# A change to a kernel

A Trainium2 kernel in raw Bass. Each change is traced through the code before it is run; then its result is given, and at the end why.

## The inputs

The reference program's inputs, by name, type and shape:

~~~text
x: float32 [16, 100, 256]
ctx_768: float32 [16, 361, 192]
L0_xattn_Wq: float32 [256, 256]
L0_xattn_bq: float32 [256]
L0_xattn_Wk: float32 [192, 256]
L0_xattn_bk: float32 [256]
L0_xattn_Wv: float32 [192, 256]
L0_xattn_bv: float32 [256]
L0_xattn_Wo: float32 [256, 256]
L0_xattn_bo: float32 [256]
L0_ffn_router_w: float32 [256, 8]
L0_ffn_w1: float32 [8, 256, 1024]
L0_ffn_b1: float32 [8, 1024]
L0_ffn_w2: float32 [8, 1024, 256]
L0_ffn_b2: float32 [8, 256]
L0_ffn_sw1: float32 [256, 1024]
L0_ffn_sb1: float32 [1024]
L0_ffn_sw2: float32 [1024, 256]
L0_ffn_sb2: float32 [256]
L1_xattn_W_d2v: float32 [256, 192]
L1_xattn_b_d2v: float32 [256]
L1_xattn_W_img: float32 [256, 256]
L1_xattn_b_img: float32 [256]
L1_xattn_W_txt: float32 [256, 256]
L1_xattn_b_txt: float32 [256]
L1_xattn_W_att0: float32 [128, 256]
L1_xattn_b_att0: float32 [128]
L1_xattn_W_att1: float32 [128, 256]
L1_xattn_b_att1: float32 [128]
L1_xattn_W_f1: float32 [1024, 512]
L1_xattn_b_f1: float32 [1024]
L1_xattn_W_f2: float32 [256, 1024]
L1_xattn_b_f2: float32 [256]
L1_ffn_wf: float32 [256, 256]
L1_ffn_uf: float32 [256, 256]
L1_ffn_bf: float32 [256]
L1_ffn_wi: float32 [256, 256]
L1_ffn_ui: float32 [256, 256]
L1_ffn_bi: float32 [256]
L1_ffn_wc: float32 [256, 256]
L1_ffn_uc: float32 [256, 256]
L1_ffn_bc: float32 [256]
L1_ffn_wo: float32 [256, 256]
L1_ffn_uo: float32 [256, 256]
L1_ffn_bo: float32 [256]
L1_ffn_in_c: float32 [256]
~~~

## The kernel

This version passes the check below. Parts that the changes do not touch are left out, as marked.

~~~python
import struct
from contextlib import ExitStack
import concourse.bass as bass
from concourse import mybir
F32 = mybir.dt.float32
BF16 = mybir.dt.bfloat16
F16 = mybir.dt.float16
I32 = mybir.dt.int32
ALU = mybir.AluOpType
ACT = mybir.ActivationFunctionType
AX = mybir.AxisListType
RMAX = bass.bass_isa.ReduceOp.max
B, T, C = 16, 100, 256
NTOK = B * T
KV, CK = 361, 192
CC = C // 128
# ... lines 17 to 26 left out
CAP = -(-2 * 5 * NTOK // (4 * E))
# ... lines 28 to 39 left out
def build(nc, a, out):
    ctx = ExitStack()
    with ctx:
        def sb(name, shape, dt=F32):
            return ctx.enter_context(nc.sbuf_tensor(name, shape, dt))
        def sem(name):
            return ctx.enter_context(nc.semaphore(name))
        ps = ctx.enter_context(nc.psum_tensor("ps", [128, 8, 512], F32))
        bank = [ps[:, n, :] for n in range(8)]
        x = sb("x", [T, B, C])
        xn = sb("xn", [T, B, C])
        xnT = sb("xnT", [128, CC, NTOK])
        xh, xl = (xnT[:, n, :].bitcast(F16).rearrange("p (c n) -> p c n", c=CC) for n in range(2))
        const = sb("const", [128, NCONST])
        ident = const[:, C_IDENT:C_IDENT + 128]
        ones_row = const[0:1, C_ONES:C_ONES + 128]
        stats = sb("stats", [T, B, 6])
        meanvar = sb("meanvar", [T, B, 2])
        vareps = sb("vareps", [T, B])
        stddev = sb("stddev", [T, B])
        rstd = sb("rstd", [T, B])
# ... lines 61 to 63 left out
        def col(name):
            return cols[:, COLS[name][0]:COLS[name][0] + COLS[name][1] // 128]
# ... lines 66 to 71 left out
        ln_var, ln_std, ln_xn, ln_tr, ln_hi, ln_ev = (sem(f"ln_{n}") for n in ("var", "std", "xn", "tr", "hi", "ev"))
# ... lines 73 to 78 left out
        oscale = sb("oscale", [128, 8])
        pmax = sb("pmax", [128, 64])
# ... lines 81 to 85 left out
        D2V, IMG, TXT, ATT, F1, F2 = 0, 1, 2, 3, 5, 6
        w_q = [sb(f"wq_{name}", [rows_, k, n], F16) for name, rows_, k, n in WEIGHTS]
        GATES = ["c", "f", "i"]
        class Steps:
            def __init__(self, s):
                self.s, self.n = s, 0
            def inc(self, ins):
                self.n += 1
                ins.then_inc(self.s, 1)
            def sync(self, eng):
                eng.wait_ge(self.s, self.n)
        vs = Steps(vchain)
        def open_stats(v, g):
# ... lines 99 to 101 left out
            vs.inc(i)
            vs.sync(v)
            for b in range(LB * g, LB * (g + 1)):
                i = v.bn_aggr(meanvar[:, b, :], stats[:, b, :])
            i.then_inc(ln_var, 1)
        def open_std(s, g):
            of = slice(LB * g, LB * (g + 1))
            s.wait_ge(ln_var, g + 1)
            s.activation(stddev[:, of], meanvar[:, of, 1], ACT.Sqrt, bias=eps_col[:, :]).then_inc(ln_std, 1)
        def open_norm(v, g):
            of = slice(LB * g, LB * (g + 1))
            v.wait_ge(ln_std, g + 1)
            vs.inc(v.reciprocal(rstd[:, of], stddev[:, of]))
            vs.sync(v)
            for b in range(LB * g, LB * (g + 1)):
                v.tensor_scalar(xn[:, b, :], x[:, b, :], meanvar[:, b, 0:1], rstd[:, b:b + 1],
                                ALU.subtract, ALU.mult).then_inc(ln_xn, 1)
# ... lines 119 to 124 left out
        def open_shift(v, g):
            of = slice(LB * g, LB * (g + 1))
            v.wait_ge(ln_std, g + 1)
            vs.inc(v.reciprocal(rstd[:, of], stddev[:, of]))
            vs.sync(v)
            v.scalar_tensor_tensor(vareps[:, of], meanvar[:, of, 0], -1.0, rstd[:, of], ALU.mult, ALU.mult
                                   ).then_inc(ln_rec, 1)
        def open_norm_scalar(s, g):
            s.wait_ge(ln_rec, g - 1)
            for b in range(LB * g, LB * (g + 1)):
                s.activation(xn[:, b, :], x[:, b, :], ACT.Identity, scale=rstd[:, b:b + 1], bias=vareps[:, b:b + 1]
                             ).then_inc(ln_xn, 1)
        def open_turn(pe, g):
            for n in range(2 * g, 2 * g + 2):
                pe.wait_ge(ln_xn, 2 * n + 2)
                if n >= 4:
                    pe.wait_ge(ln_ev, n - 1)
                elif n >= 2:
                    pe.wait_ge(v_ev, n - 1)
                for c in range(CC):
                    for b in range(2):
                        o = (c * 2 + b) * T
                        i = pe.transpose(open_bank(n)[:, o:o + T], xn[:, 2 * n + b, c * 128:(c + 1) * 128],
                                         ident[0:T, 0:T])
                i.then_inc(ln_tr, 1)
        def open_high(s, g):
            for n in range(2 * g, 2 * g + 2):
                s.wait_ge(ln_tr, n + 1)
                s.copy(ln_out(xh, n), ln_bank(n)).then_inc(ln_hi, 1)
        def open_low(v, g):
            for n in range(2 * g, 2 * g + 2):
                v.wait_ge(ln_hi, n + 1)
                v.tensor_tensor(ln_out(xl, n), ln_bank(n), ln_out(xh, n), ALU.subtract).then_inc(ln_ev, 1)
# ... lines 158 to 163 left out
        def ln_tensor(pe, k):
            for n in range(B // 2):
                pe.wait_ge(ln_xn, k * B + 2 * n + 2)
                for c in range(CC):
                    for b in range(2):
                        o = (c * 2 + b) * T
                        i = pe.transpose(bank[n][:, o:o + T], xn[:, 2 * n + b, c * 128:(c + 1) * 128],
                                         ident[0:T, 0:T])
                i.then_inc(ln_tr, 1)
# ... lines 173 to 175 left out
        NG, GT = 4, NTOK // 4
        NB = NG + E
        x_d = nc.dram_tensor("tokens", (1 + NTOK, C), F32, kind="Internal").ap()
# ... lines 179 to 188 left out
        bv_col = col("L0_xattn_bv_heads")
# ... lines 190 to 226 left out
        even_b = [(ctx_raw[0:T, :, :, :].rearrange("p a c k -> p (a c k)") if n == 3 else
                   xnT[0:T, :, :].rearrange("p c n -> p (c n)"))
# ... lines 229 to 278 left out
        def split_weight(v, name):
# ... lines 280 to 282 left out
            else:
                v.wait_ge(w_in[name], 16)
                vs.inc(v.tensor_scalar(hi, src, WS, None, ALU.mult))
                vs.sync(v)
            if name in ("Wq", "Wk"):
                for n in range(2 * CC):
                    i = v.scalar_tensor_tensor(lo[:, n, :, :], src[:, n, :, :], WS, hi[:, n, :, :], ALU.mult,
                                               ALU.subtract)
            else:
                i = v.scalar_tensor_tensor(lo, src, WS, hi, ALU.mult, ALU.subtract)
# ... lines 293 to 316 left out
        def k_gpsimd(g, b, c):
            g.wait_ge(k_h, 2 * b + c + 1)
            g.tensor_tensor(kp[:, 1, c, 0:KV], k32[c][:, :], kp[:, 0, c, 0:KV], ALU.subtract).then_inc(k_l, 1)
# ... lines 320 to 343 left out
        def q_gpsimd(g, b):
# ... lines 345 to 349 left out
            g.tensor_tensor(qp[:, 1, :, :], q32[:, :, :], qp[:, 0, :, :], ALU.subtract).then_inc(q_l, 1)
# ... lines 351 to 402 left out
        def m_tensor(pe, b, half):
            pe.wait_ge(m_c, 2 * b + half + 1)
            pe.transpose(MT_, m32c[:, :], ident[0:T, 0:T]).then_inc(m_mm, 1)
# ... lines 406 to 409 left out
        def m_low(v, b, half):
            v.wait_ge(m_h, 2 * b + half + 1)
            v.tensor_tensor(mT[:, half, 1, :], MT_, mT[:, half, 0, :], ALU.subtract).then_inc(m_l, 1)
# ... lines 413 to 426 left out
        def s_vector(v, b, p, i, at):
            v.wait_ge(s_mm, NP * b + i + 1)
            v.tensor_reduce(m32[p][:, 2 * i:2 * i + 2], ps[0:T, at:at + 2, 0:KV], AX.X, ALU.max).then_inc(m_max, 1)
# ... lines 430 to 476 left out
        def inv_vector(v, b):
            v.wait_ge(den_dma, 32 * b + 16)
            v.reciprocal(inv[:, :], den[:, :]).then_inc(o_r, 1)
# ... lines 480 to 501 left out
        def y_vector(v, b):
            v.wait_ge(y_mm0, b + 1)
            xb = x[:, bass.ds(b, 1), :].rearrange("p o c -> p (o c)")
            v.tensor_tensor(xb, UB_[0:T, 0:C], xb, ALU.add).then_inc(y_x, 1)
# ... lines 506 to 516 left out
        def c_gpsimd(g, b, p, c):
            g.wait_ge(c_h, 2 * b + c + 1)
            g.tensor_tensor(ctxp[p][1][:, c, :], ctx_f32[p][:, c, :], ctxp[p][0][:, c, :], ALU.subtract).then_inc(c_l, 1)
# ... lines 520 to 523 left out
        def a_tensor(pe, b, t, p):
            q = 1 - p
            for i in range(NP):
                if is_first(b) and i == 0:
                    pe.wait_ge(m_max, NP)
                    pe.wait_ge(floor_in, 16)
                    pe.wait_ge(ln_ev, B // 2)
# ... lines 531 to 689 left out
        def last_vector(v, b):
# ... lines 691 to 695 left out
            for k in range(HG):
                n = slice(k * T, (k + 1) * T)
                v.reciprocal(rden[:, n], bank[0][:, n]).then_inc(o_r, 1)
# ... lines 699 to 736 left out
        def guard_row_vector(v):
            v.wait_ge(yb_mm, 4)
            v.scalar_tensor_tensor(even_row[:, :], UB_[0:B, 0:C], 1.0 / (KV), ybias_b[0:B, :], ALU.mult, ALU.add
# ... lines 740 to 748 left out
        def guard_flag_vector(v, i):
            if i == 0:
                v.wait_ge(k_32, 2 * B)
                v.wait_ge(q_32, B)
                vs.inc(v.tensor_scalar(guard_z[:, :], qk_sum[:, :, :].rearrange("p a b -> p (a b)"), 0.0, None,
                                       ALU.mult))
                vs.sync(v)
                v.tensor_reduce(guard[:, 0:1], guard_z[:, :], AX.X, ALU.add).then_inc(yb_ev, 1)
            if i == 3:
                v.wait_ge(yb_ev, 6)
                vs.inc(v.tensor_scalar(guard[0:T, 2:3], guard[0:T, 1:2], 0.0, None, ALU.is_equal))
                vs.sync(v)
                v.tensor_scalar(guard[0:T, 3:4], guard[0:T, 2:3], -1.0, 1.0, ALU.mult, ALU.add).then_inc(yb_ev, 1)
# ... lines 762 to 771 left out
        def guard_even_gpsimd(g, n):
            g.wait_ge(x_in[n], 48)
            wait(g, sel_in, 80 + n)
            part = xn[:, LB * n:LB * (n + 1), :]
            g.tensor_tensor(part, part, even_b[n], ALU.add).then_inc(sel_in, 1)
        def guard_select(v, n):
# ... lines 778 to 781 left out
            vs.inc(v.copy_predicated(x[:, of, :].rearrange("p b c -> p (b c)"),
                                     guard[0:T, 3:4].bitcast(I32).broadcast_to((T, LB * C)),
                                     xn[:, of, :].rearrange("p b c -> p (b c)")))
        def mid_stats(v, g):
# ... lines 786 to 789 left out
            vs.inc(i)
            vs.sync(v)
            for b in of:
                i = v.bn_aggr(meanvar[:, b, :], stats[:, b, :])
            if g % 2:
                i.then_inc(ln_var, 1)
        def mid_std(s, half):
            of = slice(half * B // 2, (half + 1) * B // 2)
            s.wait_ge(ln_var, LG + half + 1)
            s.activation(stddev[:, of], meanvar[:, of, 1], ACT.Sqrt, bias=eps_col[:, :]).then_inc(ln_std, 1)
        def mid_rstd(v, half):
            of = slice(half * B // 2, (half + 1) * B // 2)
            v.wait_ge(ln_std, LG + half + 1)
            vs.inc(v.reciprocal(rstd[:, of], stddev[:, of]))
        def mid_norm(v, g):
            vs.sync(v)
            for b in range(LB * g, LB * (g + 1)):
                v.tensor_scalar(xn[:, b, :], x[:, b, :], meanvar[:, b, 0:1], rstd[:, b:b + 1],
                                ALU.subtract, ALU.mult).then_inc(ln_xn, 1)
        def mid_turn(pe, g):
            for n in range(2 * g, 2 * g + 2):
                pe.wait_ge(ln_xn, B + 2 * n + 2)
                for c in range(CC):
                    for b in range(2):
                        o = (c * 2 + b) * T
                        i = pe.transpose(bank[n][:, o:o + T], xn[:, 2 * n + b, c * 128:(c + 1) * 128],
                                         ident[0:T, 0:T])
                i.then_inc(ln_tr, 1)
        def mid_copy(s, g):
            for n in range(2 * g, 2 * g + 2):
                s.wait_ge(ln_tr, B // 2 + n + 1)
                s.copy(xnT[:, :, n * 2 * T:(n + 1) * 2 * T].rearrange("p c (b t) -> p c b t", b=2),
                       bank[n][:, 0:4 * T].rearrange("p (c b t) -> p c b t", c=CC, b=2)).then_inc(ln_ev, 1)
# ... lines 823 to 841 left out
        NX = CC * NTOK // C
        pick_x = xnT[0:T, :, :].rearrange("p c n -> p (c n)")
        pick_more = sr("pick_more", [T, B - NX, C])
        def pick(n, b):
            if n == 0:
                return xn[:, b, :]
# ... lines 848 to 885 left out
        def route_tensor(pe, lo, hi):
            pe.wait_ge(wb_in, 16 * 3)
            pe.wait_ge(ln_ev, B // 2 + 2 * hi)
            for b in range(LB * lo, LB * hi):
                for k in range(CC):
                    i = pe.matmul(bank[0][0:T, b * E:(b + 1) * E], xnT[:, k, b * T:(b + 1) * T], rw[:, k, :],
# ... lines 892 to 923 left out
        def route_vector(v, fill):
            def step(i):
                vs.inc(i)
# ... lines 927 to 931 left out
            vs.inc(v.memset(ones_b[:, :], 1.0))
# ... lines 933 to 935 left out
            step(v.tensor_reduce(lmax[:, :], lg, AX.X, ALU.max))
            v.tensor_tensor(logit[:, :, :], lg, bt(lmax), ALU.subtract).then_inc(r_exp_in, 1)
            v.wait_ge(r_exp, 1)
            step(v.tensor_reduce(esum[:, :], hit[:, :, :], AX.X, ALU.add))
            step(v.reciprocal(erec[:, :], esum[:, :]))
            step(v.tensor_tensor(gates[:, :, :], hit[:, :, :], bt(erec), ALU.mult))
            for n in range(2):
                of = gates if n == 0 else score
                step(v.tensor_reduce(top_gate[:, :], of[:, :, :], AX.X, ALU.max))
                step(v.tensor_tensor(hit[:, :, :], of[:, :, :], bt(top_gate), ALU.is_equal))
                step(v.tensor_tensor(slot_e[:, :, :], hit[:, :, :], rank_b, ALU.mult))
                step(v.tensor_reduce(top_rank[:, :], slot_e[:, :, :], AX.X, ALU.max))
                v.tensor_tensor(onehot[n][:, :, :], rank_b, bt(top_rank), ALU.is_equal).then_inc(r_hot, 1)
                v.wait_ge(r_hot, n + 1)
                if n == 0:
                    step(v.tensor_scalar(onehot_n[:, :, :], onehot[0][:, :, :], -1.0, 1.0, ALU.mult, ALU.add))
# ... lines 952 to 955 left out
            step(v.tensor_tensor(pos2[:, :, :], pos[1], count1[:, None, :].broadcast_to(BE), ALU.add))
            for n, q in ((0, pos[0]), (1, pos2[:, :, :])):
# ... lines 958 to 960 left out
                step(v.tensor_reduce(gate[n][:, :], slot_e[:, :, :], AX.X, ALU.add))
                step(v.tensor_tensor(slot2[:, :, :], q, mask[n][:, :, :], ALU.mult))
                step(v.tensor_reduce(slot_f[:, :], slot2[:, :, :], AX.X, ALU.add))
                step(v.tensor_tensor(slot_e[:, :, :], mask[n][:, :, :], rank_b, ALU.mult))
                step(v.tensor_reduce(rank_f[:, :], slot_e[:, :, :], AX.X, ALU.add))
                step(v.tensor_scalar(page_f[:, :], slot_f[:, :], 0.25, -0.375, ALU.mult, ALU.add))
                step(v.tensor_scalar(page_f[:, :], page_f[:, :], MAGIC, None, ALU.add))
                step(v.tensor_scalar(page_f[:, :], page_f[:, :], MAGIC, None, ALU.subtract))
                step(v.scalar_tensor_tensor(line_f[:, :], page_f[:, :], -4.0, slot_f[:, :], ALU.mult, ALU.add))
                step(v.scalar_tensor_tensor(line_f[:, :], rank_f[:, :], -4.0, line_f[:, :], ALU.mult, ALU.add))
# ... lines 971 to 975 left out
                step(v.scalar_tensor_tensor(slot_f[:, :], rank_f[:, :], -float(CAP), slot_f[:, :], ALU.mult, ALU.add))
                step(v.tensor_scalar(slot_f[:, :], slot_f[:, :], float(E * CAP), float(E * CAP - 1), ALU.add, ALU.min))
                v.tensor_copy(back[n][:, :], slot_f[:, :]).then_inc(r_idx, 1)
            step(v.tensor_tensor(gsum[:, :], gate[0][:, :], gate[1][:, :], ALU.add))
            step(v.tensor_scalar(gsum[:, :], gsum[:, :], 1.1920929e-07, None, ALU.max))
            step(v.reciprocal(gsum[:, :], gsum[:, :]))
# ... lines 982 to 991 left out
        def width(n):
            return GT if is_shared(n) else CAP
# ... lines 994 to 1016 left out
        def turn_tensor(pe, n, t, p):
            pe.wait_ge(xe_in[p], loaded(t))
            pe.wait_ge(x_l, CC * n)
            for c in range(CC):
                for j in range(4):
                    i = pe.transpose(bank[c][:, j * CT:(j + 1) * CT], xe[p][:, j, c * 128:(c + 1) * 128],
                                     ident[0:CT, 0:CT])
                i.then_inc(x_t, 1)
        def group_of(n):
            return xnT[:, :, n * GT:(n + 1) * GT]
        def turn_scalar(s, n, p):
            wait(s, f_h, FC * (n - 1))
            if is_shared(n):
                s.wait_ge(ln_ev, B // 2 + 2 * (n + 1))
                s.copy(xep[p][0][:, :, 0:GT], group_of(n)).then_inc(x_h, CC)
# ... lines 1032 to 1035 left out
        def turn_vector(v, n, p):
            if is_shared(n):
                v.wait_ge(x_h, CC * (n + 1))
                v.tensor_tensor(xep[p][1][:, :, 0:GT], group_of(n), xep[p][0][:, :, 0:GT], ALU.subtract
                                ).then_inc(x_l, CC)
                return
            for c in range(CC):
                v.wait_ge(x_h, CC * n + c + 1)
                v.tensor_tensor(xep[p][1][:, c, :], bank[c][:, 0:CAP], xep[p][0][:, c, :], ALU.subtract
# ... lines 1045 to 1059 left out
        def low_vector(v, n, p, f):
            m = width(n)
            v.wait_ge(f_s, FC * n + f + 1)
            v.tensor_tensor(hTp[p][1][:, f, 0:m], hT[:, f % 3, 0:m], hTp[p][0][:, f, 0:m], ALU.subtract
# ... lines 1064 to 1075 left out
        def first_vector(v, n, h):
            v.wait_ge(w1_h, 2 * weights_of(n) + h + 1)
            v.scalar_tensor_tensor(half_of(w1p[1], h), half_of(sw1, h), WS, half_of(w1p[0], h), ALU.mult, ALU.subtract
                                   ).then_inc(w1_l, 1)
        def second_vector(v, n, p, part):
# ... lines 1081 to 1086 left out
            else:
                v.wait_ge(w2_s, 2 * weights_of(n) + 1)
                v.scalar_tensor_tensor(lo[:, :, :], sw2[:, :, :], WS, hi[:, :, :], ALU.mult, ALU.subtract
                                       ).then_inc(w2_s, 1)
        def out_vector(v, n, t, p, j):
            v.wait_ge(f_o, 4 * n + j + 1)
            if is_shared(n):
                v.wait_ge(x_bias, 1 + n + 1)
                b = 4 * n + j
                v.scalar_tensor_tensor(x[:, b, :], bank[4 + j % 3][0:T, 0:C], 0.1 / WS, x[:, b, :],
                                       ALU.mult, ALU.add).then_inc(f_y, 1)
# ... lines 1098 to 1101 left out
            v.scalar_tensor_tensor(ye[p][:, j, :], bank[4 + j % 3][0:CT, 0:C], 1.0 / WS, b2[p][:, :],
                                   ALU.mult, ALU.add).then_inc(f_y, 1)
        def shared_bias_gpsimd(g):
            g.wait_ge(x_bias, 1)
            for n in range(NG):
                g.wait_ge(ln_xn, B + 4 * (n + 1))
                part = x[:, 4 * n:4 * (n + 1), :]
                g.tensor_tensor(part, part, pick_more[:, 0:1, :].broadcast_to((T, 4, C)), ALU.add).then_inc(x_bias, 1)
# ... lines 1110 to 1152 left out
        def step_vector(v, n, t, p):
# ... lines 1154 to 1164 left out
            if isinstance(n, int) and n == NG + 4:
                v.wait_ge(stage_used, 16)
                quant_max(v, CTX, 8)
# ... lines 1168 to 1189 left out
        def opening_vector(v):
            v.memset(pmax[:, :], 0.0)
# ... lines 1192 to 1223 left out
        token_half = [x_d[1 + h * NTOK // 2:1 + (h + 1) * NTOK // 2, :].rearrange("(b t) c -> t b c", t=T) for h in range(2)]
# ... lines 1225 to 1255 left out
        area1 = sc_("area1", [128, FC * NTOK])
        area2 = sc_("area2", [128, CC * NKV])
        area3 = sc_("area3", [128, CC * (NKV + 2)], F16)
        fused = sc_("fused", [128, CC, NTOK])
# ... lines 1260 to 1263 left out
        ctx_half = [t.bitcast(F16) for t in (xn[0:KC, :, :].rearrange("p b c -> p (b c)"),
                                             xnT[0:KC, :, :].rearrange("p c n -> p (c n)"))]
        CTX_X = B * C // KV
        CTX_AT = 2 * CC * NTOK - 2 * KV * (B - CTX_X)
# ... lines 1268 to 1282 left out
        h_q = area2[:, 0:FC * NTOK // 2].bitcast(F16).rearrange("p (f n) -> p f n", f=FC)
        cat_q = area3[:, 0:2 * CC * NTOK].rearrange("p (c n) -> p c n", c=2 * CC)
# ... lines 1285 to 1288 left out
            at2[0] += n
            if len(shape) == 2:
                v = v.rearrange("p (a b) -> p a b", a=shape[0])
            return v
        Q = 4
        kvT = [over_vis(128, KV) for _ in range(Q)]
        kvt = [over_vis(KT, KJ, 128) for _ in range(Q)]
        neg_s = [over_vis(T, KV) for _ in range(Q)]
        prob = [over_vis(T, KP) for _ in range(Q)]
        probT = [over_vis(KT, KJ, T) for _ in range(Q)]
        f12 = [over_vis(128, 2 * T) for _ in range(2)]
        small = over_vis(T, 3, Q)
        txt_q = over_vis(128, CC * NTOK // 2).bitcast(F16).rearrange("p (c n) -> p c n", c=CC)
        UNITS = B
        ROUND_ACT = {2: 8, 4: 10, 6: 12, 8: 14}
# ... lines 1304 to 1310 stand in the diff
        stage_used = sem("stage_used")
        q_max, q_all, q_scale = sem("q_max"), sem("q_all"), sem("q_scale")
        c_p1, c_q, c_mm, c_ev, c_pm = (sem(f"c_{n}") for n in ("p1", "q", "mm", "ev", "pm"))
        n_k, n_v, n_ke, n_ve, n_f, n_s, n_sc, n_e, n_p, n_t, n_pte, n_o, n_u = (
            sem(f"n_{n}") for n in ("k", "v", "ke", "ve", "f", "s", "sc", "e", "p", "t", "pte", "o", "u"))
        h_mm, h_ev, h_p1, h_q2, y_mm, y_ev, pad_set = (sem(f"h_{n}") for n in ("mm", "ev", "p1", "q2", "ymm", "yev", "pad"))
        x_moe = sem("x_moe")
        def quant_scale(v, k, products):
            v.wait_ge(q_all, k + 1)
            vs.inc(v.tensor_scalar(iscale[:, k:k + 1], gmax[:, k:k + 1], 1e-8, 1.0 / 127.0 / ULP, ALU.max, ALU.mult))
            vs.sync(v)
            i = v.reciprocal(iinv[:, k:k + 1], iscale[:, k:k + 1])
            for at_, w in products:
                i = v.tensor_tensor(oscale[:, at_:at_ + 1], iscale[:, k:k + 1], wscale[:, w:w + 1], ALU.mult)
            i.then_inc(q_scale, 1)
            v.wait_ge(q_scale, k + 1)
        def quant_max(v, k, parts):
            vs.sync(v)
            v.tensor_reduce(cmax[:, k:k + 1], pmax[:, 0:parts], AX.X, ALU.max).then_inc(q_max, 1)
        def quant_gpsimd(g, ks_):
            for k in ks_:
                g.wait_ge(q_max, k + 1)
                g.partition_all_reduce(gmax[:, k:k + 1], cmax[:, k:k + 1], 128, RMAX).then_inc(q_all, 1)
# ... lines 1334 to 1368 left out
        def total_vector(v):
            v.wait_ge(stage_used, 4)
            v.tensor_tensor(wsum[:, F1:F1 + 1], wsum[:, F1:F1 + 1], wsum[:, 7:8], ALU.add).then_inc(w_sum, 1)
        def threshold_vector(v):
# ... lines 1373 to 1376 left out
            vs.inc(i)
            vs.sync(v)
            v.tensor_scalar(wthr[:, :], wscale[:, :], 0.5, None, ALU.mult)
            vs.inc(v.tensor_scalar(wneg[:, :], wscale[:, :], -0.5, None, ALU.mult))
            vs.sync(v)
        def sign_vector(v, item):
            v.wait_ge(stage_in[item % 2], base[4 + item])
            for n, lo, hi, view in raw_views(item, item % 2):
                rows_, q = WEIGHTS[n][1], w_q[n][:, lo:hi, :]
                vs.inc(v.tensor_scalar(q, view, wneg[0:rows_, n:n + 1], None, ALU.is_lt))
                vs.sync(v)
                done = v.scalar_tensor_tensor(q, view, wthr[0:rows_, n:n + 1], q, ALU.is_gt, ALU.subtract)
            done.then_inc(stage_used, 1)
        def context_vector(v, pair, i):
            v.wait_ge(stage_in[i], 16 * (pair + 1) + base[6 + i])
            v.tensor_reduce(pmax[0:KC, bass.ds(2 * pair + i, 1)],
                            ctx_view(i), AX.XY, ALU.max, apply_absolute_value=True).then_inc(stage_used, 1)
# ... lines 1394 to 1420 left out
        def lin_tensor(pe, n, w, src):
            for b in range(B):
                if n == 0:
                    pe.wait_ge((c_p1, c_q)[b % 2], b // 2 + 1)
                else:
                    pe.wait_ge(c_p1, B // 2 + b + 1)
                    pe.wait_ge(d_evict, 2 * len(EVICT_DVE))
                if n == 0 and b == 2:
                    pe.wait_ge(f_y, 4 * NB)
                if n == 0 and b - 4 in EVICT_DVE:
                    pe.wait_ge(d_evict, 2 * (EVICT_DVE.index(b - 4) + 1))
# ... lines 1432 to 1444 left out
        def lin_evict_vector(v, b):
            for c in range(CC):
                v.wait_ge(c_mm, 2 * b + c + 1)
                v.tensor_scalar(batch_of(vis_f, b)[:, c, :], lin_bank(b, c)[:, 0:KV], oscale[:, D2V:D2V + 1],
                                col("L1_xattn_b_d2v")[:, c:c + 1], ALU.mult, ALU.add).then_inc(d_evict, 1)
        def lin_max_vector(v, n, dst, b):
            if n == 0 and b in EVICT_DVE:
                v.wait_ge(d_evict, 2 * (EVICT_DVE.index(b) + 1))
            else:
                v.wait_ge(c_ev, scalar_evicted(n, b))
            v.tensor_reduce(pmax[:, b:b + 1], batch_of(dst, b), AX.XY, ALU.max, apply_absolute_value=True
# ... lines 1456 to 1462 left out
        def att_tensor(pe):
# ... lines 1464 to 1499 left out
            for u in range(UNITS):
# ... lines 1501 to 1510 left out
                for q in range(2):
                    pe.wait_ge(n_p, 2 * u + q + 1)
                    for j in range(KJ):
                        i = pe.transpose(bank[4 + q][0:KT, j * T:(j + 1) * T],
                                         prob[at_slot(u, q)][:, j * KT:(j + 1) * KT], ident[0:T, 0:T])
                    i.then_inc(n_t, 1)
            values_out(UNITS - 1)
        def att_scalar(s):
            def keys(u):
# ... lines 1520 to 1522 left out
                for q in range(2):
                    s.wait_ge(n_k, 2 * u + q + 1)
                    s.activation(kvT[at_slot(u, q)], bank[q][:, 0:KV], ACT.Identity,
                                 scale=oscale[:, ATT + r:ATT + r + 1], bias=col(f"L1_xattn_b_att{r}")).then_inc(n_ke, 1)
            keys(0)
            for u in range(UNITS):
# ... lines 1529 to 1538 left out
                if u in ROUND_ACT:
                    round_scalar(s, IMG_, img_f, img_q, 128, ROUND_ACT[u])
        def att_gpsimd(g):
            g.wait_ge(h_ev, 8)
            def half_sum(u):
                pair, r = unit_of(u)
                if r == 0 and u < UNITS:
                    tok = pair_tokens(pair)
                    wait(g, n_s, 2 * (u - 1))
                    g.tensor_tensor(f12[u % 2], fused[:, 0, tok], fused[:, 1, tok], ALU.add).then_inc(n_f, 1)
# ... lines 1549 to 1554 left out
        def att_vector(v):
            def values(u):
# ... lines 1557 to 1559 left out
                for q in range(2):
                    v.wait_ge(n_v, 2 * u + q + 1)
                    v.scalar_tensor_tensor(kvt[at_slot(u, q)],
                                           bank[2 + q][0:KT, 0:KJ * 128].rearrange("p (j c) -> p j c", j=KJ),
                                           oscale[0:KT, ATT + r:ATT + r + 1],
                                           att_b[r][:, None, :].broadcast_to((KT, KJ, 128)),
                                           ALU.mult, ALU.add).then_inc(n_ve, 1)
            def normalise(u, q):
                at = at_slot(u, q)
                v.wait_ge(n_e, 2 * u + q + 1)
                vs.inc(v.reciprocal(small[:, 2, at:at + 1], small[:, 1, at:at + 1]))
# ... lines 1571 to 1573 left out
            def update(u):
# ... lines 1575 to 1578 left out
                if unit_of(u)[1] == 0:
                    v.scalar_tensor_tensor(f12[u % 2], bank[6 + u % 2][:, 0:2 * T], 0.2, f12[u % 2], ALU.mult, ALU.add)
                v.scalar_tensor_tensor(fused[:, :, tok], bank[6 + u % 2][:, None, 0:2 * T].broadcast_to((128, CC, 2 * T)),
                                       0.1, fused[:, :, tok], ALU.mult, ALU.add).then_inc(n_u, 1)
            def fused_max(column, lo, hi):
                return v.tensor_reduce(pmax[:, column:column + 1], fused[:, :, lo * T:hi * T], AX.XY, ALU.max,
                                       apply_absolute_value=True)
            values(0)
            for u in range(UNITS):
# ... lines 1588 to 1591 left out
                                    accum_out=small[:, 0, at:at + 1]).then_inc(n_sc, 1)
                normalise(u, 0)
                update(u - 1)
                normalise(u, 1)
                values(u + 1)
                if u in ROUND_DVE:
                    round_vector(v, IMG_, img_f, img_q, 128, ROUND_DVE[u])
                if u % 4 == 1 and u > 4:
                    v.wait_ge(n_u, u - 1)
                    fused_max(u // 4 - 1, u // 4 * 4 - 4, u // 4 * 4)
            v.wait_ge(n_u, UNITS - 1)
            fused_max(3, B - 4, B - 2)
            update(UNITS - 1)
            v.wait_ge(n_u, UNITS)
            vs.inc(fused_max(5, B - 2, B))
# ... lines 1607 to 1613 stand in the diff
                else:
                    pe.wait_ge(h_q2, n // 4 + 1)
                for k in range(CC):
                    i = pe.matmul(bank[n][:, 0:GT], w_q[TXT][:, k, (n % 2) * 128:(n % 2 + 1) * 128],
                                  txt_q[:, k, (n // 2) * GT:(n // 2 + 1) * GT], start=(k == 0), stop=(k == 1))
                i.then_inc(h_mm, 1)
            pe.wait_ge(h_ev, 8)
            att_tensor(pe)
            for n in range(4 * FC):
                f, g = n // 4, n % 4
                if f == 0:
                    pe.wait_ge(h_q2, 2 + g + 1)
                    if g % 2 == 0:
                        pe.wait_ge(h_p1, 2 + g // 2 + 1)
                if n >= 8:
                    pe.wait_ge(h_ev, n + 1)
                for k in range(4):
                    i = pe.matmul(bank[n % 8][:, 0:GT], w_q[F1][:, k, f * 128:(f + 1) * 128],
                                  cat_q[:, k, g * GT:(g + 1) * GT], start=(k == 0), stop=(k == 3))
                i.then_inc(h_mm, 1)
            pe.wait_ge(h_ev, 8 + 4 * FC)
# ... lines 1635 to 1639 left out
        def hid_part(h, m):
            g, half = m // 2, m % 2
            return h[:, half * FC // 2:(half + 1) * FC // 2, g * GT:(g + 1) * GT]
# ... lines 1643 to 1653 left out
                    pe.wait_ge(h_q2, 6 + g + 1)
                for f in range(half * FC // 2, (half + 1) * FC // 2):
                    for b in range(LB * g, LB * (g + 1)):
                        i = pe.matmul(y_bank(b)[0:T, b % 2 * C:(b % 2 + 1) * C], h_q[:, f, b * T:(b + 1) * T],
                                      w_q[F2][:, f, :], start=(f == 0 and b % 2 == 0), stop=(f == FC - 1),
                                      skip_group_check=True)
                        if f == FC - 1 and b % 2:
                            i.then_inc(y_mm, 1)
        def y2_vector(v, g):
            for b in range(LB * g, LB * (g + 1), 2):
                v.wait_ge(y_mm, b // 2 + 1)
                if b == 0:
                    v.wait_ge(x_bias, 1 + NG + B)
                v.scalar_tensor_tensor(x[:, b:b + 2, :], y_bank(b)[0:T, :].rearrange("p (b c) -> p b c", b=2),
                                       oscale[0:T, F2:F2 + 1], x[:, b:b + 2, :], ALU.mult, ALU.add).then_inc(y_ev, 2)
        def x_b2_gpsimd(g, n):
            if n == 0:
                g.wait_ge(c_b_in, 48)
                g.wait_ge(ln_xn, 3 * B)
            g.tensor_tensor(x[:, n, :], x[:, n, :], f2_b[:, :], ALU.add).then_inc(x_bias, 1)
        def last_stats(v, g):
            of = slice(LB * g, LB * (g + 1))
            v.wait_ge(y_ev, LB * (g + 1))
            for b in range(LB * g, LB * (g + 1)):
                i = v.bn_stats(stats[:, b, :], x[:, b, :])
            vs.inc(i)
            vs.sync(v)
            for b in range(LB * g, LB * (g + 1)):
                i = v.bn_aggr(meanvar[:, b, :], stats[:, b, :])
            i.then_inc(ln_var, 1)
        def last_std(s, lo, hi):
            of = slice(LB * lo, LB * hi)
            s.wait_ge(ln_var, LG + 3 + hi)
            s.activation(stddev[:, of], meanvar[:, of, 1], ACT.Sqrt, bias=eps_col[:, :]).then_inc(ln_std, hi - lo)
        def last_rstd(v, lo, hi):
            of = slice(LB * lo, LB * hi)
            v.wait_ge(ln_std, LG + 3 + hi)
            v.reciprocal(rstd[:, of], stddev[:, of]).then_inc(ln_rec, hi - lo)
        def last_norm(e, g):
            e.wait_ge(ln_rec, 2 + g + 1)
            for b in range(LB * g, LB * (g + 1)):
                e.tensor_scalar(xn[:, b, :], x[:, b, :], meanvar[:, b, 0:1], rstd[:, b:b + 1],
                                ALU.subtract, ALU.mult).then_inc(ln_xn, 1)
        TURNED = {1: 1, 5: 2, 6: 3}
        def turn_bank(n):
            return bank[(0 if n < 2 else 4) + n % 2]
        def last_turn(pe, g):
            for n in range(2 * g, 2 * g + 2):
                pe.wait_ge(ln_xn, 3 * B + 2 * n + 2)
                if g == 1:
                    pe.wait_ge(y_ev, B)
                if g >= 2:
                    pe.wait_ge(ln_ev, 3 * (B // 2) + n - 1)
                for c in range(CC):
                    for b in range(2):
                        o = (c * 2 + b) * T
                        i = pe.transpose(turn_bank(n)[:, o:o + T], xn[:, 2 * n + b, c * 128:(c + 1) * 128],
                                         ident[0:T, 0:T])
                i.then_inc(ln_tr, 1)
        def turn_view(n):
            return turn_bank(n)[:, 0:4 * T].rearrange("p (c t) -> p c t", c=CC)
        def last_high(s, g):
            for n in range(2 * g, 2 * g + 2):
                s.wait_ge(ln_tr, 3 * (B // 2) + n + 1)
                s.copy(ln_out(xh, n), turn_view(n)).then_inc(ln_hi, 1)
        def last_low(v, g):
            for n in range(2 * g, 2 * g + 2):
                v.wait_ge(ln_hi, B // 2 + n + 1)
                v.tensor_tensor(ln_out(xl, n), turn_view(n), ln_out(xh, n), ALU.subtract).then_inc(ln_ev, 1)
        def layer2_scalar(s):
            s.wait_ge(c_p1, B // 2)
            s.wait_ge(c_q, B // 2)
            for b in range(B):
                if b == B // 2 - 1:
                    s.wait_ge(ys_out[1], 16 * (E // 2 + 1))
                if b not in EVICT_DVE:
                    lin_scalar(s, 0, vis_f, oscale[:, D2V:D2V + 1], col("L1_xattn_b_d2v"), False, b)
            s.wait_ge(ys_out[0], 16 * (E // 2 + 1))
            s.wait_ge(q_scale, VIS + 1)
            for b in range(B + 2):
                if b in EVICT_DVE:
                    s.wait_ge(d_evict, 2 * (EVICT_DVE.index(b) + 1))
                if b < B:
                    round_scalar(s, VIS, vis_f, vis_q, 128, b)
                if b >= 2:
                    lin_scalar(s, 1, img_f, oscale[:, IMG:IMG + 1], col("L1_xattn_b_img"), True, b - 2)
            s.wait_ge(ln_var, LG + 3)
            s.activation(stddev[:, :], vareps[:, :], ACT.Sqrt).then_inc(ln_std, 1)
            s.wait_ge(q_scale, IMG_ + 1)
            for b in range(0, 4, 2):
                round_scalar(s, IMG_, img_f, img_q, 128, b)
            for n in range(B // 2):
                s.wait_ge(ln_tr, 2 * (B // 2) + n + 1)
                s.copy(xnT[:, :, n * 2 * T:(n + 1) * 2 * T].rearrange("p c (b t) -> p c b t", b=2),
                       bank[n][:, 0:4 * T].rearrange("p (c b t) -> p c b t", c=CC, b=2)).then_inc(ln_ev, 1)
            for b in range(4, B // 2, 2):
                round_scalar(s, IMG_, img_f, img_q, 128, b)
            s.wait_ge(q_scale, TEXT + 1)
# ... lines 1752 to 1758 stand in the diff
                             ).then_inc(h_ev, 1)
            s.wait_ge(pad_set, 1)
            att_scalar(s)
            s.wait_ge(q_scale, CAT + 1)
            for g in range(0, 4, 2):
                at = slice(g * GT, (g + 1) * GT)
                s.activation(cat_q[:, 0:CC, at], fused[:, :, at], ACT.Copy, scale=iinv[:, CAT:CAT + 1]).then_inc(h_p1, 1)
            for n in range(4 * FC):
                f, g = n // 4, n % 4
                s.wait_ge(h_mm, 8 + n + 1)
                s.activation(h_f[:, f, g * GT:(g + 1) * GT], bank[n % 8][:, 0:GT], ACT.Relu,
                             scale=oscale[:, F1:F1 + 1], bias=col("L1_xattn_b_f1")[:, f:f + 1]).then_inc(h_ev, 1)
            s.wait_ge(q_scale, HID + 1)
            for m in range(0, 8, 2):
                s.activation(hid_part(h_q, m), hid_part(h_f, m), ACT.Copy, scale=iinv[:, HID:HID + 1]).then_inc(h_p1, 1)
            last_std(s, 0, 1)
        def combine_vector(v, i):
            if i > 0:
                vs.sync(v)
            if i >= 3 and i - 3 < B:
                last = v.bn_aggr(meanvar[:, i - 3, :], stats[:, i - 3, :])
            if i >= 2 and i - 2 < B:
                last = v.bn_stats(stats[:, i - 2, :], x[:, i - 2, :])
            if i >= 1 and i - 1 < B:
                last = v.scalar_tensor_tensor(x[:, i - 1, :], pick(1, i - 1), weight[1][:, i - 1:i], x[:, i - 1, :],
                                              ALU.mult, ALU.add)
            if i < B:
                v.wait_ge(got[i // 2], 64)
                last = v.scalar_tensor_tensor(x[:, i, :], pick(0, i), weight[0][:, i:i + 1], x[:, i, :],
                                              ALU.mult, ALU.add)
            vs.inc(last)
        def layer2_vector(v):
# ... lines 1791 to 1794 left out
                if b + 1 in EVICT_DVE:
                    lin_evict_vector(v, b + 1)
                lin_max_vector(v, 0, vis_f, b)
            v.wait_ge(c_pm, B)
            quant_max(v, VIS, B)
            quant_scale(v, VIS, [(IMG, IMG)])
            for b in range(B + 2):
                if b >= 2:
                    lin_max_vector(v, 1, img_f, b - 2)
                combine_vector(v, b)
            v.wait_ge(c_pm, 2 * B)
            quant_max(v, IMG_, B)
            combine_vector(v, B + 2)
            vs.sync(v)
            v.tensor_scalar(vareps[:, :], meanvar[:, :, 1], LN_EPS, None, ALU.add).then_inc(ln_var, 1)
            vs.inc(v.tensor_scalar(avg[:, :, :], avg_sum[:, :, :], 1.0 / KV, None, ALU.mult))
# ... lines 1811 to 1829 stand in the diff
                                ).then_inc(h_q2, 1)
            for q in range(Q):
# ... lines 1832 to 1837 stand in the diff
            att_vector(v)
            quant_max(v, CAT, 6)
            quant_scale(v, CAT, [(F1, F1)])
            for g in range(4):
                at = slice(g * GT, (g + 1) * GT)
                if g % 2:
                    v.tensor_scalar(cat_q[:, 0:CC, at], fused[:, :, at], iinv[:, CAT:CAT + 1], None, ALU.mult)
                for c in range(CC):
                    i = v.tensor_scalar(cat_q[:, CC + c, at].rearrange("p (b t) -> p b t", b=4),
                                        avg[:, c, 4 * g:4 * (g + 1), None].broadcast_to((128, 4, T)),
                                        iinv[:, CAT:CAT + 1], None, ALU.mult)
                i.then_inc(h_q2, 1)
            for n in range(4 * FC):
                f, g = n // 4, n % 4
                v.wait_ge(h_ev, 8 + n + 1)
                vs.inc(v.tensor_reduce(pmax[:, n:n + 1], h_f[:, f, g * GT:(g + 1) * GT], AX.X, ALU.max))
# ... lines 1854 to 1857 left out
            quant_max(v, HID, 4 * FC)
# ... lines 1859 to 1882 left out
        raw_at, part_at = [FC * NTOK // 2], [0]
# ... lines 1884 to 1887 left out
        def part_tile():
            if part_at[0] + CC * C // 2 <= CC * NTOK:
                v = fused[:, :, :].rearrange("p c n -> p (c n)")[:, part_at[0]:part_at[0] + CC * C // 2]
# ... lines 1891 to 1905 left out
        hT_ = sd_("hT_", [128, CC, NTOK])
# ... lines 1907 to 1915 left out
        def cell_tensor(pe):
            def inputs(t, p):
# ... lines 1918 to 1920 left out
                if isinstance(t, int) and t % LB == 0 and t // LB < LG:
                    pe.wait_ge(ln_ev, 3 * (B // 2) + 2 * (t // LB + 1))
# ... lines 1923 to 1930 left out
            def body(t, _, p, last=False):
# ... lines 1932 to 1957 left out
                if isinstance(t, int) and t == 7:
                    pe.wait_ge(ln_ev, 4 * (B // 2))
# ... lines 1960 to 1970 left out
            for b in range(B):
                pe.wait_ge(d_th, b // 4 + 1)
                wait(pe, d_x, b // 2 - 5)
                for c in range(CC):
                    i = pe.transpose(bank[b // 2 % 6][0:T, (b % 2 * CC + c) * 128:(b % 2 * CC + c + 1) * 128],
                                     hT_[:, c, b * T:(b + 1) * T], ident[:, :])
                if b % 2:
                    i.then_inc(d_tr, 1)
        def cell_weights_gpsimd(g_):
# ... lines 1980 to 1989 left out
            quant_gpsimd(g_, [HID])
            for n, g in enumerate(GATES):
                g_.wait_ge(d_half, 4 + n + 1)
                g_.tensor_tensor(wup[g][1], wu[g], wup[g][0], ALU.subtract).then_inc(d_half, 1)
        def cell_weights_vector(v, g):
            v.wait_ge(d_wh, (GATES + ["o"]).index(g) + 1)
            v.scalar_tensor_tensor(wxp[g][1], wx[g], WS, wxp[g][0], ALU.mult, ALU.subtract).then_inc(d_wl, 1)
        def half_bias_vector(v):
            for n, g in enumerate(GATES[1:]):
                v.tensor_scalar(half_b[:, n, :], col(f"L1_ffn_b{g}"), 0.5, None, ALU.mult).then_inc(d_wl, 1)
        def cell_scalar(s):
            def body(t, _, p):
                for c in range(CC):
                    s.wait_ge(d_pre, CC * t + c + 1)
                    for n, g in enumerate(GATES):
                        if n == 0:
                            s.activation(cand[:, c, :], gate_out(p, n, c), ACT.Tanh, scale=1.0 / WS,
                                         bias=col(f"L1_ffn_b{g}")[:, c:c + 1]).then_inc(d_act, 1)
# ... lines 2008 to 2015 left out
            for g in range(4):
                v = hT_[:, :, g * GT:(g + 1) * GT]
                s.wait_ge(d_sum, g + 1)
                s.activation(v, v, ACT.Tanh).then_inc(d_th, 1)
        def cell_vector(v):
            first = col("L1_ffn_in_c")[:, :, None].broadcast_to((128, CC, T))
            v.tensor_scalar(cell_h[0][:, :, :], first, 2.0, None, ALU.mult).then_inc(d_ch, CC)
            v.tensor_scalar(cell[:, :, :], first, 2.0, None, ALU.mult).then_inc(d_c, CC)
            def low(t, p, c):
                v.wait_ge(d_ch, CC * t + c + 1)
                v.wait_ge(d_c, CC * t + c + 1)
                v.tensor_tensor(cell_l[p][:, c, :], cell[:, c, :], cell_h[p][:, c, :], ALU.subtract).then_inc(d_cl, 1)
            for c in range(CC):
                low(0, 0, c)
            def body(t, _, p):
                for c in range(CC):
                    v.wait_ge(d_act, NG_ * t + 3 * c + 2)
                    v.scalar_tensor_tensor(keep[:, c, :], sig[:, c, :], 1.0, cell[:, c, :], ALU.add, ALU.mult)
                    v.wait_ge(d_act, NG_ * t + 3 * (c + 1))
                    v.scalar_tensor_tensor(new[:, c, :], sig[:, CC + c, :], 1.0, cand[:, c, :], ALU.add, ALU.mult
                                           ).then_inc(d_t, 1)
                    v.wait_ge(d_t, CC * t + c + 1)
                    v.scalar_tensor_tensor(cell_h[1 - p][:, c, :], keep[:, c, :], 0.5, new[:, c, :], ALU.mult, ALU.add
                                           ).then_inc(d_ch, 1)
                    v.scalar_tensor_tensor(cell[:, c, :], keep[:, c, :], 0.5, new[:, c, :], ALU.mult, ALU.add
# ... lines 2041 to 2054 left out
            vs.inc(v.tensor_copy(cuo[:, :, :], bank[6][:, 0:CC * T].rearrange("p (c t) -> p c t", c=CC)))
            vs.sync(v)
            v.wait_ge(d_wev, B)
            for g in range(4):
                for c in range(CC):
                    h4 = hT_[:, c, g * GT:(g + 1) * GT].rearrange("p (b t) -> p b t", b=4)
                    i = v.tensor_tensor(h4, h4, cuo[:, c, None, :].broadcast_to((128, 4, T)), ALU.add)
                i.then_inc(d_sum, 1)
            for n in range(B // 2):
                v.wait_ge(d_tr, n + 1)
                v.tensor_tensor(x[:, 2 * n:2 * n + 2, :], x[:, 2 * n:2 * n + 2, :],
                                bank[n % 6][0:T, :].rearrange("p (b c) -> p b c", b=2), ALU.add).then_inc(d_x, 1)
# ... lines 2067 to 2079 left out
        def _(v):
            vs.inc(v.memset(eps_col[:, :], LN_EPS))
# ... lines 2082 to 2113 left out
        def _(g):
# ... lines 2115 to 2143 left out
            g.wait_ge(ln_xn, 2 * B)
            shared_bias_gpsimd(g)
            for h in range(2):
                g.wait_ge(ys_out[h], 16)
            g.wait_ge(zero_out, 16)
            g.wait_ge(r_idx, 3)
            for e in range(E):
                expert_gather(g, e)
            quant_gpsimd(g, [CTX])
            for p in range(2):
                g.wait_ge(ys_out[p], 16 * (E // 2 + 1))
            for b in range(B):
                for n in range(2):
                    wait(g, c_mm, 2 * ctx_read(n, b))
                    g.indirect_dma_start(pick(n, b), None, ys_d,
                                         bass.IndirectOffsetOnAxis(ap=back[n][:, b:b + 1], axis=0)
# ... lines 2160 to 2166 stand in the diff
            for n in range(1, LG):
                last_norm(g, n)
        @block.scalar
        def _(s):
            for name in ("Wk", "Wq", "Wv"):
                raw = w_in_[name][0]
                s.dma_start(raw[:, :, :], a[f"L0_xattn_{name}"].rearrange("(k p) n -> p k n", k=raw.shape[1])
                            ).then_inc(w_in[name], 16)
            s.wait_ge(vchain, 1)
            s.activation(avg_q[0:T, 0, 0:1], eps_col[:, :], ACT.Sqrt)
            c_scalar(s, 0, 0, 0, 0)
            c_scalar(s, 0, 0, 0, 1)
            s.wait_ge(k_pad, 1)
            s.copy(ks_flat[1][32:64, :].bitcast(F32), ks_flat[0][32:64, :].bitcast(F32)).then_inc(set_s, 1)
            wq_high(s)
# ... lines 2182 to 2243 left out
        def _(pe):
# ... lines 2245 to 2251 left out
            pe.wait_ge(ln_ev, 2)
# ... lines 2253 to 2293 left out
        def _(sp):
# ... lines 2295 to 2339 left out
            for b in range(B):
                a_sync(sp, b, b // 2, b % 2)
                if B - 7 <= b < B - 7 + LG:
                    n = b - (B - 7)
                    sp.wait_ge(ln_tr, B // 2)
                    sp.dma_start(xn[:, LB * n:LB * (n + 1), :], x_all[:, LB * n:LB * (n + 1), :]).then_inc(x_in[n], 16)
# ... lines 2346 to 2359 left out
            for h in range(2):
                sp.wait_ge(ln_xn, B + (h + 1) * B // 2)
                sp.dma_start(token_half[h], xn[:, h * B // 2:(h + 1) * B // 2, :]).then_inc(ys_out[h], 16)
# ... lines 2363 to 2397 left out
COLS, NCOLS = packed([("L0_xattn_bq", C), ("L0_xattn_bk", C), ("L0_xattn_bv_heads", HG * 128), ("L0_ffn_sb1", FF), ("L0_ffn_b1", E * FF),
                      ("L1_xattn_b_d2v", C), ("L1_xattn_b_img", C), ("L1_xattn_b_txt", C),
# ... lines 2400 to 2403 left out
C_IDENT, C_ONES, C_UPPER, C_RANK, C_BASE, C_TOKEN = 0, 128, 256, 384, 384 + E, 384 + 2 * E
# ... lines 2405 to 2459 left out
~~~

## The check

Each version is built for the chip and then run in the instruction-level simulator with its race detector on. The run must end, and the outputs must be finite and agree with the reference within bounds. A version can fail by a data race, a semaphore race, a deadlock, NaN or inf, wrong values, a read of memory that it has not written, or a refusal by the build. The simulator fills memory that was never written with NaN and refuses most reads of bytes that still belong to an earlier tile.

## Change 1, to the kernel above

~~~diff
--- before.py
+++ after.py
@@ -1304,7 +1304,8 @@
         ROUND_DVE = {0: 5, 1: 7, 3: 9, 4: 11, 6: 13, 8: 15}
         ULP = 2.0 ** -24
         CTX, VIS, IMG_, TEXT, CAT, HID = range(6)
-        d_evict = sem("d_evict")
+        d_evict, txt_std, txt_xn = sem("d_evict"), sem("txt_std"), sem("txt_xn")
+        TXT_G = B - 6
         c_b_in = sem("c_b_in")
         w_sum, w_tot = sem("w_sum"), sem("w_tot")
         stage_in = [sem(f"stage_in{p}") for p in range(2)]
@@ -1607,7 +1608,17 @@
         def layer2_tensor(pe):
             lin_tensor(pe, 0, w_q[D2V], ctx_q)
             lin_tensor(pe, 1, w_q[IMG], lambda b: vis_q[:, :, b * KV:(b + 1) * KV])
-            ln_tensor(pe, 2)
+            for n in range(B // 2):
+                if 2 * n < TXT_G:
+                    pe.wait_ge(ln_xn, 2 * B + 2 * n + 2)
+                else:
+                    pe.wait_ge(txt_xn, 2 * n + 2 - TXT_G)
+                for c in range(CC):
+                    for b in range(2):
+                        o = (c * 2 + b) * T
+                        i = pe.transpose(bank[n][:, o:o + T], xn[:, 2 * n + b, c * 128:(c + 1) * 128],
+                                         ident[0:T, 0:T])
+                i.then_inc(ln_tr, 1)
             for n in range(8):
                 if n // 2 % 2 == 0:
                     pe.wait_ge(h_p1, n // 4 + 1)
@@ -1752,7 +1763,7 @@
             for g in range(0, 4, 2):
                 s.activation(txt_q[:, :, g * GT:(g + 1) * GT], group_of(g), ACT.Copy, scale=iinv[:, TEXT:TEXT + 1]
                              ).then_inc(h_p1, 1)
-            for n in range(8):
+            for n in range(0, 8, 2):
                 s.wait_ge(h_mm, n + 1)
                 s.activation(fused[:, n % 2, (n // 2) * GT:(n // 2 + 1) * GT], bank[n][:, 0:GT], ACT.Identity,
                              scale=oscale[:, TXT:TXT + 1], bias=col("L1_xattn_b_txt")[:, n % 2:n % 2 + 1]
@@ -1811,19 +1822,18 @@
             v.memset(lmax[:, :], 0.0).then_inc(x_moe, 1)
             quant_scale(v, IMG_, [(ATT, ATT), (ATT + 1, ATT + 1)])
             v.wait_ge(ln_std, LG + 3)
-            vs.inc(v.reciprocal(rstd[:, :], stddev[:, :]))
-            vs.sync(v)
-            for b in range(B):
+            v.reciprocal(rstd[:, :], stddev[:, :]).then_inc(txt_std, 1)
+            v.wait_ge(txt_std, 1)
+            for b in range(TXT_G):
                 v.tensor_scalar(xn[:, b, :], x[:, b, :], meanvar[:, b, 0:1], rstd[:, b:b + 1],
                                 ALU.subtract, ALU.mult).then_inc(ln_xn, 1)
             for b in range(1, 4, 2):
                 round_vector(v, IMG_, img_f, img_q, 128, b)
-            for h in range(2):
-                v.wait_ge(ln_ev, 2 * (B // 2) + (h + 1) * B // 4)
-                i = v.tensor_reduce(pmax[:, h:h + 1], xnT[:, :, h * NTOK // 2:(h + 1) * NTOK // 2], AX.XY, ALU.max,
-                                    apply_absolute_value=True)
+            for h in range(4):
+                v.wait_ge(ln_ev, 2 * (B // 2) + (h + 1) * B // 8)
+                i = v.tensor_reduce(pmax[:, h:h + 1], group_of(h), AX.XY, ALU.max, apply_absolute_value=True)
             vs.inc(i)
-            quant_max(v, TEXT, 2)
+            quant_max(v, TEXT, 4)
             quant_scale(v, TEXT, [(TXT, TXT)])
             for g in range(1, 4, 2):
                 v.tensor_scalar(txt_q[:, :, g * GT:(g + 1) * GT], group_of(g), iinv[:, TEXT:TEXT + 1], None, ALU.mult
@@ -1832,6 +1842,11 @@
                 i = v.memset(prob[q][:, KV:KP], 0.0)
             i.then_inc(pad_set, 1)
             vs.inc(v.memset(img_q[:, :, NKV:NKV + 2], 0.0))
+            for n in range(1, 8, 2):
+                v.wait_ge(h_mm, n + 1)
+                v.tensor_scalar(fused[:, n % 2, (n // 2) * GT:(n // 2 + 1) * GT], bank[n][:, 0:GT],
+                                oscale[:, TXT:TXT + 1], col("L1_xattn_b_txt")[:, n % 2:n % 2 + 1], ALU.mult, ALU.add
+                                ).then_inc(h_ev, 1)
             v.wait_ge(h_ev, 8)
             v.wait_ge(c_b_in, 48)
             v.tensor_reduce(pmax[:, 4:5], avg[:, :, :], AX.XY, ALU.max, apply_absolute_value=True)
@@ -2160,7 +2175,12 @@
                                          ).then_inc(got[b // 2], 16)
                 if b == 2:
                     quant_gpsimd(g, [VIS])
-            quant_gpsimd(g, range(IMG_, TEXT + 1))
+            quant_gpsimd(g, [IMG_])
+            g.wait_ge(txt_std, 1)
+            for b in range(TXT_G, B):
+                g.tensor_scalar(xn[:, b, :], x[:, b, :], meanvar[:, b, 0:1], rstd[:, b:b + 1],
+                                ALU.subtract, ALU.mult).then_inc(txt_xn, 1)
+            quant_gpsimd(g, [TEXT])
             att_gpsimd(g)
             quant_gpsimd(g, [CAT])
             cell_weights_gpsimd(g)
~~~

### Trace

Step 1. The diff, hunk by hunk.
- Semaphores `txt_std` and `txt_xn` are added, and `TXT_G = B - 6 = 10`.
- `layer2_tensor`: `ln_tensor(pe, 2)` is inlined. Pairs n = 0..4 wait on `ln_xn`, and n = 5..7 wait on `txt_xn`. Banks 0..7, `ln_tr`.
- Scalar text eviction: `range(0, 8, 2)` only; `fused`, `h_ev`.
- `layer2_vector`: `rstd` now signals `txt_std`. The normalise loop covers b = 0..9. Text maxima go to four `pmax` columns.
- `layer2_vector`: the odd banks are evicted into `fused[:, 1, ...]`, incrementing `h_ev`.
- gpsimd block: `quant_gpsimd` is split, and between the parts gpsimd normalises b = 10..15 and increments `txt_xn`.

Step 2. Does gpsimd read settled values of `rstd`, `meanvar` and `x`? The producer is `v.reciprocal(rstd[:, :], stddev[:, :]).then_inc(txt_std, 1)`, and `g.wait_ge(txt_std, 1)` follows its completion. `meanvar` and `x` come from `combine_vector`, whose stages end in `vs.inc(last)` with `vs.sync(v)` between them. After `combine_vector(v, B + 2)` another `vs.sync(v)` precedes the `vareps` op, and scalar's `stddev` waits on that op's `ln_var`. The reciprocal waits for `ln_std`. All three inputs are therefore complete before `txt_std` reaches 1.

Step 3. Can the gpsimd writes of `xn[:, 10..15, :]` meet an older reader? `pick(0, b)` is `xn[:, b, :]`, filled by the indirect DMA and read by `combine_vector`. Those DMAs were awaited by `v.wait_ge(got[i // 2], 64)`, and the reads are behind the vector chain of step 2. Vector writes rows 0..9 and gpsimd rows 10..15, so they are disjoint. The instruction form equals that of `last_norm(g, n)`, already issued on gpsimd with SBUF operands only, so no PSUM operand reaches that engine.

Step 4. Transposes. First trip n = 0 waits `ln_xn >= 2*16 + 2 = 34`; n = 4 waits 42, which ten increments on top of 32 supply. n = 5 waits `txt_xn >= 12 - 10 = 2`, rows 10 and 11; n = 7 waits 6, rows 14 and 15. Each threshold has one producing queue. Are banks 5..7 free? Their former readers are the evictions of `lin_tensor`. Vector passed `v.wait_ge(c_pm, 2 * B)` before `rstd`, and those maxima waited for the evictions, so `txt_std` carries that order to gpsimd and on to PE.

Step 5. Does splitting `quant_gpsimd` create a cycle? Vector runs `quant_max(IMG_)`, then `quant_scale(IMG_)` waits `q_all >= 3`. Gpsimd does `[IMG_]` before waiting on `txt_std`, so vector gets past it. `[TEXT]` needs `q_max >= 4`, which needs `ln_ev` through 32, hence all transposes, hence `txt_xn` 6. Gpsimd has issued those six already. No cycle arises here.

Step 6. Text maxima. Thresholds are `ln_ev >= 16 + 2, 20, 22, 24` for h = 0..3, and `group_of(h)` spans 400 tokens, or two pairs of 200. Columns 0..3 are written and `quant_max(v, TEXT, 4)` reads them. Only the last reduction carries `vs.inc(i)`. On one in-order vector queue completions follow, and the printed code orders its `bn_stats` runs in that same form. Column 4 is written later and is outside 0:4. The later `fused_max` writes to 0..3 come behind `quant_scale(TEXT)`, which waited for the TEXT reduction's result.

Step 7. Evictions. Scalar handles banks 0, 2, 4, 6 and vector 1, 3, 5, 7, with `h_mm` thresholds 2, 4, 6, 8. PE waits `h_p1` 1, then `h_q2` 1, and so on, all of which vector has issued before its eviction loop. `h_ev` now has two incrementing engines. Is there a wait below 8 that either could meet? The printed waits are `h_ev, 8` on PE, vector and gpsimd, and larger ones afterwards; 8 needs all eight increments. The operands are a PSUM tensor with `[128, 1]` SBUF pointers and an fp32 SBUF output. That is allowed: a vector instruction may take one tensor input from PSUM, as the Trainium skill's page on PSUM says. Engines reading together use different banks.

Step 8. Which other waits counted the increments moved off `ln_xn`? The opening gives 16 and the middle norm 32. The third norm formerly gave 48, and now gives 32 + 10 = 42. Remaining absolute thresholds, unchanged by the diff:
- `x_b2_gpsimd`, n == 0: `g.wait_ge(ln_xn, 3 * B)`, that is 48.
- `last_turn`: `pe.wait_ge(ln_xn, 3 * B + 2 * n + 2)`, that is 50 up to 64.

Step 9. Can 48 be reached by something else before gpsimd gets there? The only later increments are those of `last_norm`. It waits `ln_rec >= 2 + g + 1`; the third of these comes from `last_rstd`, which waits `ln_std`, after `last_std` waits `ln_var`, after `last_stats` waits `y_ev >= LB * (g + 1)`. `y_ev` comes from `y2_vector`, where b == 0 has `v.wait_ge(x_bias, 1 + NG + B)`, or 21 with NG = 4. The shared path brings `x_bias` to 1 + 4 = 5, and the other 16 are the `x_b2_gpsimd` increments. The first of those stands behind the wait for 48. The call site is in left-out lines, but the 21 needs those calls.

Step 10. Could the true base be higher, hiding the loss? The middle turn waits `B + 2 * n + 2`, gpsimd waits `2 * B`, and the old third turn waited `2 * B + 2 * n + 2`, for exactly sixteen increments per norm. Had more arrived early, these waits would not guard their rows. The last transposes would need 64 as well, while the total is 42 + 16 = 58. So even if gpsimd were past its wait, `last_turn` at n = 5 would want 60 and never get it.

Step 11. Weighing. The new accesses in steps 2 to 7 are ordered. The certain fault is the count: gpsimd stops at `ln_xn >= 48` with 42, vector stops at `x_bias >= 21`, and no engine can raise either. It holds on every schedule, and no earlier race was found. The forecast is a deadlock.

Verdict before the run: it deadlocks (chance of passing: 3 in 100).

### Result

The version deadlocked.

~~~text
DeadlockException: Deadlock detected!
simulate(): machine quiescent with 41 timeline(s) still parked — deadlock:
  core 0 I-10047: parked on SemWait { wait: SyncWait { sync_type: semaphore, id: 221, ant_name: Some("n_f"), wait_mode: sem_ge_imm, wait_value: Some(3), wait_reg: None }, receive_overhead_ns: 12 }
  core 0 I-13102: parked on SemWait { wait: SyncWait { sync_type: semaphore, id: 229, ant_name: Some("n_u"), wait_mode: sem_ge_imm, wait_value: Some(16), wait_reg: None }, receive_overhead_ns: 0 }
  core 0 I-1863: parked on SemWait { wait: SyncWait { sync_type: semaphore, id: 222, ant_name: Some("n_s"), wait_mode: sem_ge_imm, wait_value: Some(9), wait_reg: None }, receive_overhead_ns: 7 }
  core 0 I-3089: parked on SemWait { wait: SyncWait { sync_type: semaphore, id: 109, ant_name: Some("ln_xn"), wait_mode: sem_ge_imm, wait_value: Some(48), wait_reg: None }, receive_overhead_ns: 35 }
[cut]
~~~

## Why change 1 failed

Another version passed the same check. Against the failing version:

~~~diff
--- before.py
+++ after.py
@@ -1680,7 +1680,7 @@
         def x_b2_gpsimd(g, n):
             if n == 0:
                 g.wait_ge(c_b_in, 48)
-                g.wait_ge(ln_xn, 3 * B)
+                g.wait_ge(ln_xn, 2 * B + TXT_G)
             g.tensor_tensor(x[:, n, :], x[:, n, :], f2_b[:, :], ALU.add).then_inc(x_bias, 1)
         def last_stats(v, g):
             of = slice(LB * g, LB * (g + 1))
@@ -1710,7 +1710,7 @@
             return bank[(0 if n < 2 else 4) + n % 2]
         def last_turn(pe, g):
             for n in range(2 * g, 2 * g + 2):
-                pe.wait_ge(ln_xn, 3 * B + 2 * n + 2)
+                pe.wait_ge(ln_xn, 2 * B + TXT_G + 2 * n + 2)
                 if g == 1:
                     pe.wait_ge(y_ev, B)
                 if g >= 2:
~~~

`x_b2_gpsimd` waits at n == 0 with `g.wait_ge(ln_xn, 3 * B)`, which is 48. The opening and middle norms give `ln_xn` 16 each. The change leaves only `for b in range(TXT_G)`, ten increments, because rows 10 to 15 now signal `txt_xn`. The count stops at 42, and gpsimd parks as the message prints.

The next source of `ln_xn` is `last_norm`. It lies behind `y2_vector`, whose `x_bias` threshold of 21 needs the sixteen `x_b2_gpsimd` increments.

The printed parks place the stop earlier, in attention. Only `half_sum` on gpsimd raises `n_f`, and the wait for 3 is unmet. The wait for 16 shows `n_u` below `UNITS`. Likely an `x_b2_gpsimd` call sits among the left-out lines of `att_gpsimd`, so gpsimd stops before its third half sum and the attention engines starve.

The repair's first hunk asks for 42. The second moves the `last_turn` base to 42, giving thresholds 44 to 58, which 42 + 16 increments reach. This is a cure. Rows 10 to 15 need no count there, since gpsimd's own `g.wait_ge(h_ev, 8)` follows the transposes that waited on `txt_xn`.

The rule comes from the code: a threshold above all reachable increments is never met. The Trainium skill's page on debugging hangs lists unsatisfiable semaphore waits as a cause, so a chip would hang too (not run).

The trace in hindsight. Step 8 decided it, with 42 against 48; step 9 showed that nothing could raise the count first, and step 10 found the second stale base.

Step 5 is false in "needs `ln_ev` through 32": three sets of eight increments make 24, as step 6 has it; the absence of a cycle there stands.

Step 7 is false in "all of which vector has issued": the `h_p1` increments are scalar's, on its `txt_q` activations, and only `h_q2` is vector's. Scalar issues them before its own eviction loop, so that wait is still met.

Step 11 is false in "vector stops at `x_bias >= 21`". The parked `n_u` wait for 16 shows that `v.wait_ge(n_u, UNITS)`, which vector meets before `y2_vector`, was unmet, so vector stopped no later than the attention stage.

Step 9 rested on a left-out call site. The second fault, the `last_turn` thresholds, is gone in the passing version. That pass also settles the doubts of steps 2 to 7 for the simulator.

To carry over. When part of a loop's increments moves to a new semaphore, list every later absolute threshold on the old one, in functions the diff leaves alone too, and recompute each from the new total.
